# A change to a kernel

A Trainium2 kernel in Tile for eight cores. Each change is traced through the code before it is run; then its result is given, and at the end why.

## The inputs

From the reference program:

~~~python
kernel_name = 'mk_cond_seq_d2_seqx_r4_d7d582'
~~~

The reference program's inputs, by name, type and shape, before any split over the cores:

~~~text
x: bfloat16 [2, 1024, 256]
cond_1024: bfloat16 [2, 256]
L0_cond_W_mod: bfloat16 [256, 1536]
L0_cond_b_mod: bfloat16 [1536]
L0_cond_W_qkv: bfloat16 [256, 3072]
L0_cond_W_out: bfloat16 [1024, 256]
L0_cond_b_out: bfloat16 [256]
L0_cond_W1: bfloat16 [256, 1024]
L0_cond_b1: bfloat16 [1024]
L0_cond_W2: bfloat16 [1024, 256]
L0_cond_b2: bfloat16 [256]
L1_cond_norm_g: bfloat16 [256]
L1_cond_norm_b: bfloat16 [256]
L1_cond_Wq: bfloat16 [256, 256]
L1_cond_bq: bfloat16 [256]
L1_cond_Wk: bfloat16 [256, 256]
L1_cond_bk: bfloat16 [256]
L1_cond_Wv: bfloat16 [256, 256]
L1_cond_bv: bfloat16 [256]
L1_cond_emb_W: bfloat16 [256, 512]
L1_cond_emb_b: bfloat16 [512]
L1_cond_sn_g: bfloat16 [256]
L1_cond_sn_b: bfloat16 [256]
L1_cond_out_W: bfloat16 [256, 256]
L1_cond_out_b: bfloat16 [256]
~~~

## The kernel

This version passes the check below. Parts that the changes do not touch are left out, as marked.

~~~python
from contextlib import ExitStack
from concourse import bass, mybir
from concourse.libnrt import get_dma_mask_from_physical, logical_to_physical_core_id
from concourse.masks import make_identity
BF = mybir.dt.bfloat16
F32 = mybir.dt.float32
ALU = mybir.AluOpType
ACTF = mybir.ActivationFunctionType
AX = mybir.AxisListType
ET = mybir.EngineType
GROUP = [list(range(8))]
EPS = 1e-5
SET_LN_EXP, SET_GELU, SET_SILU = 6, 10, 18
SUM_LO, SUM_HI = 1e-22, 1e22
def input_shard_spec():
    return {"x": ("core_a", None, None), "cond_1024": ("core_a", None)}
def kernel(tc, ins, outs):
    nc = tc.nc
    with ExitStack() as ctx:
        const = ctx.enter_context(tc.sbuf_pool(name="const", bufs=1))
        wk = ctx.enter_context(tc.sbuf_pool(name="wk", bufs=2))
        ctx.enter_context(tc.manual_schedule())
        P = lambda shape, dt, name: const.tile(shape, dt, name=name)
        dma = nc.sync.dma_start
        def load_table(i):
            nc.scalar.add_instruction(mybir.InstLoadActFuncSet(
                name=nc.get_next_instruction_name(), engine=ET.Activation, act_func_set_id=i))
        RB = P([128, 3072], BF, "RB")
        cown = P([128, 256], BF, "cown")
        nc.gpsimd.memset(cown[:], 0.0)
        nc.gpsimd.dma_start(out=cown[0:1, :], in_=ins["cond_1024"][:, :])
        ident = P([128, 128], BF, "ident")
        make_identity(nc, ident[:])
        bm = P([128, 8], F32, "bm")
        nc.gpsimd.memset(bm[:], 1.0)
        nc.gpsimd.affine_select(out=bm[:], in_=bm[:], compare_op=ALU.is_ge, fill=0.0, base=0,
                                pattern=[[-16, 8]], channel_multiplier=1)
        nc.gpsimd.affine_select(out=bm[:], in_=bm[:], compare_op=ALU.is_ge, fill=0.0, base=15,
                                pattern=[[16, 8]], channel_multiplier=-1)
        nc.gpsimd.memset(RB[:], 0.0)
        xt = P([128, 2, 4, 256], BF, "xt")
        xv = ins["x"][0, :, :].rearrange("(g h p) f -> p h g f", p=128, h=2)
# ... lines 43 to 64 left out
        def load_bc(key, src):
            bcr[key] = P([128, 256], BF, "bc_" + key)
            dma(out=bcr[key][:], in_=src.to_broadcast([128, 256]))
# ... lines 68 to 104 left out
        def f_par():
            nc.vector.tensor_reduce(out=par[:], in_=bm[:].rearrange("p (a i) -> p i a", i=2), axis=AX.X, op=ALU.add)
        vv = P([128, 2, 8, 33], BF, "vv")
        nc.gpsimd.memset(vv[:, :, :, 32:33], 1.0)
        ots = [P([128, 8, 128], BF, f"ot{i}") for i in range(4)]
        for t in ots:
            nc.gpsimd.memset(t[:], 0.0)
        ga = [P([128, 8, 256], BF, f"ga{h}") for h in range(2)]
        b4_dve = (nc.vector.partition_id() // 4) * 4
        attn = ExitStack()
        ps = attn.enter_context(tc.psum_pool(name="ps", bufs=2))
        S_ = lambda shape=[128, 1024], dt=F32: ps.tile(shape, dt, name="s", tag="s", bufs=2)
        O_ = lambda: ps.tile([128, 2, 512], F32, name="o", tag="o", bufs=1)
        M_ = lambda shape=[128, 512], dt=F32: ps.tile(shape, dt, name="m", tag="m", bufs=2)
        mm = nc.tensor.matmul
        wu = S_()[:, 0:512]
        def warm(n):
            for _ in range(n):
                mm(wu, lhsT=zero[:, 0:128], rhs=zero[:], start=True, stop=True)
# ... lines 124 to 127 left out
        def colmm(out, r, off, first):
            mm(out, lhsT=r[:, off:off + 128], rhs=ones128[:, 0:1], start=first, stop=True, skip_group_check=True)
# ... lines 130 to 134 left out
        def stats(h, gs):
            st = wk.tile([128, 4, 6], F32, name="st")
            for g in gs:
                nc.vector.bn_stats(out=st[:, g, :], in_=xt[:, h, g, :])
            for g in gs:
                nc.vector.bn_aggr(out=mv[:, h, g, :], in_=st[:, g, :])
        def rstd(h):
            nc.scalar.activation(out=rs[:, h, :], in_=mv[:, h, :, 1], func=ACTF.Ln, bias=epsc[:])
            nc.scalar.activation(out=rs[:, h, :], in_=rs[:, h, :], func=ACTF.Exp, scale=-0.5)
        stats(0, [2, 3])
        stats(0, [0, 1])
# ... lines 146 to 149 left out
        se = wk.tile([128, 2], F32, name="se")
        sc_own = P([128, 2], BF, "sc_own")
        rstd(0)
        stats(1, [0])
        nc.vector.tensor_scalar(out=se[:], in0=pc, scalar1=-1.0, scalar2=80.0, op0=ALU.mult, op1=ALU.min)
        nc.scalar.activation(out=se[:], in_=se[:], func=ACTF.Exp)
        warm(4)
        def neg_mr(h):
            nc.vector.scalar_tensor_tensor(out=nmr[:, h, :], in0=mv[:, h, :, 0], scalar=-1.0, in1=rs[:, h, :],
                                           op0=ALU.mult, op1=ALU.mult)
        def norm_dve(h, g):
            nc.vector.tensor_scalar(out=xn[:, h, g, :], in0=xt[:, h, g, :], scalar1=mv[:, h, g, 0:1],
                                    scalar2=rs[:, h, g:g + 1], op0=ALU.subtract, op1=ALU.mult)
        def norm_act(h, g):
            nc.scalar.activation(out=xn[:, h, g, :], in_=xt[:, h, g, :], func=ACTF.Identity,
                                 scale=rs[:, h, g:g + 1], bias=nmr[:, h, g:g + 1])
        scB = P([128, 2, 128], BF, "scB")
        neg_mr(0)
# ... lines 168 to 172 left out
        norm_dve(0, 2)
        nc.vector.tensor_tensor(out=sc_own[:], in0=pc, in1=se[:], op=ALU.mult)
        stats(1, [1])
        pm = pct[:, 1, 0:4]
# ... lines 177 to 185 left out
        def transp(h, c, t):
            for g in range(4):
                nc.tensor.transpose(t[:, g * 128:(g + 1) * 128], xn[:, h, g, c * 128:(c + 1) * 128], ident[:])
        def modulate(h, c, t, eng):
            o = xnT[:, c, h * 512:(h + 1) * 512]
            if eng == "d":
                nc.vector.tensor_scalar(out=o, in0=t[:, 0:512], scalar1=modc[:, 2 + c:3 + c], scalar2=modc[:, c:c + 1],
                                        op0=ALU.mult, op1=ALU.add)
            else:
                nc.scalar.activation(out=o, in_=t[:, 0:512], func=ACTF.Identity, scale=modc[:, 2 + c:3 + c],
                                     bias=modc[:, c:c + 1])
        tE = [M_([128, 512], BF), M_([128, 512], BF)]
        for c in range(2):
            transp(0, c, tE[c])
        stats(1, [2])
        def modpart(c, lo, hi, eng):
            o = xnT[:, c, lo:hi]
            if eng == "d":
                nc.vector.tensor_scalar(out=o, in0=tE[c][:, lo:hi], scalar1=modc[:, 2 + c:3 + c],
                                        scalar2=modc[:, c:c + 1], op0=ALU.mult, op1=ALU.add)
            else:
                nc.scalar.activation(out=o, in_=tE[c][:, lo:hi], func=ACTF.Identity, scale=modc[:, 2 + c:3 + c],
                                     bias=modc[:, c:c + 1])
        modpart(0, 0, 512, "d")
        modpart(1, 0, 512, "a")
        stats(1, [3])
        ve = wk.tile([128, 4], F32, name="ve4")
        nc.vector.tensor_scalar(out=ve[:], in0=mv[:, 1, :, 1], scalar1=EPS, scalar2=None, op0=ALU.add)
        nc.gpsimd.tensor_tensor(out=rs[:, 1, :], in0=ve[:], in1=mhalf[:, 0:1].to_broadcast([128, 4]), op=ALU.pow)
        QT = [P([128, 1024], BF, f"QT{p}") for p in range(2)]
        KT = [P([128, 1024], BF, f"KT{p}") for p in range(2)]
        V = P([128, 8, 4, 65], BF, "V")
        nc.gpsimd.memset(V[:, :, :, 64:65], 1.0)
        steps = {}
        def qk(p, s, h, eng="d", part=None):
            key = ("qk", p, s, h)
            if part != 1:
                steps[key] = M_()
            t = steps[key]
            for c in range(2) if part is None else (part,):
# ... lines 226 to 229 left out
            dst = (QT if s == 0 else KT)[p][:, h * 512:(h + 1) * 512]
            if eng == "a":
                nc.scalar.copy(out=dst, in_=t[:])
            else:
                nc.vector.tensor_copy(out=dst, in_=t[:])
        def vtile(t2, part=None):
            if part != 1:
                steps[t2] = M_()
            t = steps[t2]
            for i in range(2) if part is None else (part,):
                for c in range(2):
                    mm(t[:, i * 256:(i + 1) * 256], lhsT=xnT[:, c, (t2 * 2 + i) * 128:(t2 * 2 + i + 1) * 128],
                       rhs=wqkv[:, 2, c, :], start=(c == 0), stop=(c == 1))
            if part == 0:
                return
            nc.vector.tensor_copy(out=V[:, t2 * 2:t2 * 2 + 2, :, 0:64],
                                  in_=t[:].rearrange("p (a h d) -> p a h d", a=2, h=4))
# ... lines 247 to 252 left out
        NU = len(units)
# ... lines 254 to 256 left out
        def emit_s(u):
            h, p, kt = units[u]
            s = S_()
            for e in range(2):
                r = slice(e * 64, (e + 1) * 64)
                mm(s[:, e * 512:(e + 1) * 512], lhsT=KT[p][r, kt * 128:(kt + 1) * 128],
                   rhs=QT[p][r, h * 512:(h + 1) * 512], start=True, stop=True)
            st_s[u] = s
        def emit_exp(u):
            pe = wk.tile([128, 1024], BF, name="pexp", bufs=5)
            nc.scalar.activation(out=pe[:], in_=st_s.pop(u)[:], func=ACTF.Exp, scale=0.125)
            st_p[u] = pe
        def emit_pv(u):
            h, p, kt = units[u]
            if kt == 0:
                acc[(h, p)] = O_()
            o = acc[(h, p)][:, :, 0:260].rearrange("q e (c d) -> q e c d", c=4)
            for e in range(2):
                for c in range(4):
                    mm(o[:, e, c, :], lhsT=st_p[u][:, e * 512 + c * 128:e * 512 + (c + 1) * 128],
                       rhs=V[:, kt, p * 2 + e, :], start=(kt == 0 and c == 0), stop=(kt == 7), skip_group_check=True)
        rall = P([128, 4, 2, 4], F32, "rall")
        def emit_norm(hp):
            o = acc.pop(hp)[:, :, 0:260].rearrange("q e (c d) -> q e c d", c=4)
            r = rall[:, hp[0] * 2 + hp[1], :, :]
            nc.vector.reciprocal(out=r, in_=o[:, :, :, 64])
            on = wk.tile([128, 4, 2, 64], BF, name="on")
            nc.vector.tensor_tensor(out=on[:].rearrange("q c e d -> q e c d"), in0=o[:, :, :, 0:64],
                                    in1=r.unsqueeze(3).to_broadcast([128, 2, 4, 64]), op=ALU.mult)
            return on
        def emit_send(hp, on, dve=(), guard=None):
            t = M_([128, 4, 128], BF)
            for c in range(4):
                nc.tensor.transpose(t[:, c, :], on[:, c, :, :].rearrange("q e d -> q (e d)"), ident[:])
# ... lines 291 to 304 left out
        def f_odd_tr():
            ts = [M_([128, 512], BF) for _ in range(2)]
            for c in range(2):
                transp(1, c, ts[c])
            for c in range(2):
                modulate(1, c, ts[c], "d")
        cols = P([128, 24], F32, "cols")
        colA = P([128, 2], F32, "colA")
        colB = P([128, 2], F32, "colB")
        scm = P([128, 2], F32, "scm")
        colt = {}
        def f_cols0(t):
            for j in range(4):
                colmm(t[:, j:j + 1], bmod, 768 + j * 128, j == 0)
                for c in range(2):
                    mm(t[:, j:j + 1], lhsT=wmod2[:, c, 256 + j * 128:384 + j * 128], rhs=sc_own[:, c:c + 1],
                       start=False, stop=True, skip_group_check=True)
        def f_cols0_ev(t):
            nc.vector.tensor_copy(out=cols[:, 8:10], in_=t[:, 0:2])
            nc.vector.tensor_scalar(out=scm[:], in0=t[:, 2:4], scalar1=1.0, scalar2=None, op0=ALU.add)
        def f_cols1(t):
            first = True
            for i, nm in enumerate(("L1_cond_norm_g", "L1_cond_norm_b", "L1_cond_sn_g", "L1_cond_sn_b")):
                for c in range(2):
                    colmm(t[:, i * 2 + c:i * 2 + c + 1], rows[nm], c * 128, first)
                    first = False
            for j in range(4):
                colmm(t[:, 8 + j:9 + j], rows["L1_cond_emb_b"], j * 128, False)
                for c in range(2):
                    mm(t[:, 8 + j:9 + j], lhsT=embw[:, c, j * 128:j * 128 + 128], rhs=sc_own[:, c:c + 1],
                       start=False, stop=True, skip_group_check=True)
        def f_cols1_ev(t):
            nc.vector.tensor_copy(out=cols[:, 0:8], in_=t[:, 0:8])
            nc.vector.tensor_copy(out=cols[:, 12:16], in_=t[:, 8:12])
            s1p = wk.tile([128, 2], F32, name="s1p")
            nc.vector.tensor_scalar(out=s1p[:], in0=cols[:, 12:14], scalar1=1.0, scalar2=None, op0=ALU.add)
            nc.vector.tensor_tensor(out=colA[:], in0=s1p[:], in1=cols[:, 4:6], op=ALU.mult)
            nc.vector.tensor_tensor(out=colB[:], in0=s1p[:], in1=cols[:, 6:8], op=ALU.mult)
            nc.vector.tensor_tensor(out=colB[:], in0=colB[:], in1=cols[:, 14:16], op=ALU.add)
        brows = {k: v[:] for k, v in bcr.items()}
        gmr = P([128, 2, 256], BF, "gmrows")
        def f_scB():
            nc.vector.tensor_copy(out=scB[:], in_=sc_own[:].unsqueeze(2).to_broadcast([128, 2, 128]))
        def f_brow(i):
            off, k = ((0, "gmsa"), (768, "gmlp"))[i]
            t = M_([128, 256])
            for c in range(2):
                mm(t[:], lhsT=scB[:, c, :], rhs=wmod2[:, c, off:off + 256], start=(c == 0), stop=(c == 1))
            nc.vector.tensor_tensor(out=gmr[:, i, :], in0=t[:], in1=brows["b_" + k], op=ALU.add)
            brows[k] = gmr[:, i, :]
        def f_memga():
            for t in ga:
                nc.gpsimd.memset(t[:], 0.0)
        woutb = P([128, 8, 256], BF, "woutb")
        w2b = P([128, 8, 256], BF, "w2b")
# ... lines 360 to 363 left out
        def f_fold_wout(q):
            sl = slice(q * 4, q * 4 + 4)
            nc.vector.tensor_tensor(out=woutb[:, sl, :], in0=wout[:, sl, :],
                                    in1=brows["gmsa"].unsqueeze(1).to_broadcast([128, 4, 256]), op=ALU.mult)
        def f_fold_w2(q):
            sl = slice(q * 4, q * 4 + 4)
            nc.vector.tensor_tensor(out=w2b[:, sl, :], in0=w2[:, sl, :],
                                    in1=brows["gmlp"].unsqueeze(1).to_broadcast([128, 4, 256]), op=ALU.mult)
        def f_resA():
            tmp = wk.tile([128, 256], F32, name="gbo")
            nc.gpsimd.tensor_tensor(out=tmp[:], in0=brows["gmsa"], in1=brows["b_out"], op=ALU.mult)
            nc.gpsimd.tensor_tensor(out=res0[:], in0=xown[:], in1=tmp[:].unsqueeze(1).to_broadcast([128, 2, 256]),
                                    op=ALU.add)
        def f_resB():
            nc.gpsimd.tensor_tensor(out=gb2[:], in0=brows["gmlp"], in1=brows["b2"], op=ALU.mult)
            nc.gpsimd.tensor_tensor(out=gob[:], in0=brows["gate"], in1=brows["out_b"], op=ALU.mult)
        def f_fold_ow():
            nc.gpsimd.tensor_tensor(out=owb[:], in0=lw["out_W"][:],
                                    in1=brows["gate"].unsqueeze(1).to_broadcast([128, 2, 256]), op=ALU.mult)
        x1 = P([128, 2, 256], F32, "x1")
        x2 = P([128, 2, 256], F32, "x2")
        res1 = P([128, 2, 256], F32, "res1")
        res2 = P([128, 2, 256], F32, "res2")
        hT = P([128, 2, 2, 128], BF, "hT")
        gT = P([128, 2, 8, 128], BF, "gT")
        lnv = {}
        def outproj(h, t, ps_=(0, 1)):
            for p in ps_:
                for g in range(4):
                    mm(t[:, 0:256], lhsT=OTr[(h, p)][:, bass.ds(b4_pe + g, 1), :].rearrange("p a j -> p (a j)"),
                       rhs=woutb[:, g * 2 + p, :], start=(p == 0 and g == 0), stop=(p == 1 and g == 3))
        def ln_stats(key, srcs, eng="a", mid=lambda: None):
            n = len(srcs)
            st = wk.tile([128, n, 6], F32, name="lst", bufs=4)
            if key not in lnv:
                lnv[key] = P([128, n, 2], F32, "lmv" + key), P([128, n], F32, "lrs" + key)
            m, r = lnv[key]
            for i, src in enumerate(srcs):
                nc.vector.bn_stats(out=st[:, i, :], in_=src)
            mid()
            for i in range(n):
                nc.vector.bn_aggr(out=m[:, i, :], in_=st[:, i, :])
            if eng == "p":
                ve = wk.tile([128, n], F32, name="lve", bufs=4)
                nc.vector.tensor_scalar(out=ve[:], in0=m[:, :, 1], scalar1=EPS, scalar2=None, op0=ALU.add)
                nc.gpsimd.tensor_tensor(out=r[:], in0=ve[:], in1=mhalf[:, 0:n], op=ALU.pow)
        def ln_rstd(key):
            m, r = lnv[key]
            nc.scalar.activation(out=r[:], in_=m[:, :, 1], func=ACTF.Ln, bias=epsc[:])
            nc.scalar.activation(out=r[:], in_=r[:], func=ACTF.Exp, scale=-0.5)
        def ln_apply(key, src, i=0):
            m, r = lnv[key]
            o = wk.tile([128, 256], BF, name="lno", bufs=4)
            nc.vector.tensor_scalar(out=o[:], in0=src, scalar1=m[:, i, 0:1], scalar2=r[:, i:i + 1], op0=ALU.subtract,
                                    op1=ALU.mult)
            return o
        def transpose2(o, t):
            for c in range(2):
                nc.tensor.transpose(t[:, c, :], o[:, c * 128:(c + 1) * 128], ident[:])
        def evac2(dst, t, sc, sh):
            for c in range(2):
                nc.vector.tensor_scalar(out=dst[:, c, :], in0=t[:, c, :], scalar1=sc[:, c:c + 1],
                                        scalar2=sh[:, c:c + 1], op0=ALU.mult, op1=ALU.add)
        def ff1_bias(t, half):
            for i in range(4):
                k = half * 4 + i
                mm(t[:, i * 128:(i + 1) * 128], lhsT=rows["L0_cond_b1"][:, k * 128:(k + 1) * 128], rhs=ones128[:],
                   start=(i == 0), stop=False, skip_group_check=True)
        def ff1(t, half, h, cs=(0, 1)):
            for i in range(4):
                k = half * 4 + i
                for c in cs:
                    mm(t[:, i * 128:(i + 1) * 128], lhsT=w1[:, c, k * 128:(k + 1) * 128], rhs=hT[:, h, c, :],
                       start=False, stop=(c == 1), skip_group_check=True)
        fl = P([128, 1], F32, "fl")
# ... lines 439 to 441 left out
        def g_local():
            c = wk.tile([128, 32], F32, name="gc")
            ra = rall[:].rearrange("q i e c -> q (i e c)")
            nc.vector.tensor_scalar(out=c[:], in0=ra, scalar1=1.0 / SUM_HI, scalar2=1.0 / SUM_LO, op0=ALU.max, op1=ALU.min)
            nc.vector.tensor_tensor(out=c[:], in0=c[:], in1=ra, op=ALU.is_equal)
            nc.vector.tensor_reduce(out=fl[:], in_=c[:], axis=AX.X, op=ALU.add)
        gct = P([128, 1], BF, "gct")
        def g_red():
            nc.vector.tensor_reduce(out=gct[:], in_=fg[:, :, 0], axis=AX.X, op=ALU.min)
        def g_flag(t):
            mm(t, lhsT=ones128[:], rhs=gct[:], start=True, stop=True)
        def g_int(t):
            nc.vector.tensor_scalar(out=slowi[:], in0=t, scalar1=32.0 * 128 - 0.5, scalar2=None, op0=ALU.is_lt)
        def g_load():
            gt["rv"] = nc.values_load(slowi[0:1, 0:1], engines=(ET.PE, ET.Activation, ET.DVE, ET.Pool, ET.SP), min_val=0,
                                      max_val=1, skip_runtime_bounds_check_because="written as 0 or 1 by a comparison")
        t0 = {}
        def f_t0_op(p):
            if p == 0:
                t0["po"] = M_([128, 256])
            outproj(0, t0["po"], (p,))
            if p == 1:
                nc.vector.tensor_tensor(out=x1[:, 0, :], in0=t0["po"][:], in1=res0[:, 0, :], op=ALU.add)
                ln_stats("l2_0", [x1[:, 0, :]], "p")
        def f_t0_apply():
            t0["o"] = ln_apply("l2_0", x1[:, 0, :])
        fill = {u: [] for u in range(NU + 1)}
        post = {u: [] for u in range(NU + 1)}
# ... lines 470 to 515 left out
        load_table(SET_GELU)
        colt0 = S_()
        pf0 = S_()
        def warma(n, t):
            for _ in range(n):
                mm(t[:, 0:512], lhsT=zero[:, 0:128], rhs=zero[:], start=True, stop=True)
        f_cols0(colt0)
        warma(1, pf0)
        t0t = ps.tile([128, 2, 128], BF, name="o", tag="o", bufs=1)
        emit_send(*pend, dve=[f_t0_apply], guard=lambda: (f_cols0_ev(colt0), g_local()))
        transpose2(t0["o"], t0t)
        for c in range(2):
            nc.scalar.activation(out=hT[:, 0, c, :], in_=t0t[:, c, :], func=ACTF.Identity, scale=scm[:, c:c + 1],
                                 bias=cols[:, 8 + c:9 + c])
        colt = M_()
        f_cols1(colt)
        f_cols1_ev(colt)
# ... lines 533 to 535 left out
        for half in range(2):
            ff1(pf0[:, half * 512:(half + 1) * 512], half, 0)
        nc.scalar.activation(out=gT[:, 0, :, :].rearrange("p a b -> p (a b)"), in_=pf0[:], func=ACTF.Gelu)
        nc.gpsimd.tensor_tensor(out=res1[:, 0, :], in0=x1[:, 0, :], in1=gb2[:], op=ALU.add)
        f_fold_ow()
        def ff2(h, t, ks=range(8)):
            for k in ks:
                mm(t[:], lhsT=gT[:, h, k, :], rhs=w2b[:, k, :], start=(k == 0), stop=(k == 7))
        xT2 = P([128, 2, 2, 128], BF, "xT2")
        ek = P([128, 2, 256], BF, "ek")
        qn = P([128, 2, 256], BF, "qn")
        qT = P([128, 2, 2, 128], BF, "qT")
        cx = P([128, 2, 2, 18], F32, "cx")
        gx = P([128, 8, 2, 36], F32, "gx")
        def l3_tr(h, t=None):
            o = ln_apply(f"l3_{h}", x2[:, h, :])
            t = t or T_([128, 2, 128], BF)
            transpose2(o, t)
            return t
        def l3_ev(h, t):
            evac2(xT2[:, h, :, :], t, cols[:, 0:2], cols[:, 2:4])
        def k_mm(h):
            pk = T_([128, 2, 128])
            for o in range(2):
                for c in range(2):
                    mm(pk[:, o, :], lhsT=lw["Wk"][:, c, o * 128:(o + 1) * 128], rhs=xT2[:, h, c, :],
                       start=(c == 0), stop=(c == 1))
            return pk
        def k_max(h, pk):
            nm = wk.tile([128, 2], BF, name="nm")
            nc.vector.tensor_reduce(out=nm[:], in_=pk[:], axis=AX.X, op=ALU.max, negate=True)
            dg = wk.tile([128, 2, 128], BF, name="dg")
            nc.vector.tensor_tensor(out=dg[:], in0=ident[:].unsqueeze(1).to_broadcast([128, 2, 128]),
                                    in1=nm[:].unsqueeze(2).to_broadcast([128, 2, 128]), op=ALU.mult)
            nc.vector.tensor_copy(out=cx[:, h, :, 17], in_=nm[:])
            return dg
        def kv_mm(h):
            pkt, pvt = T_([128, 256]), T_([128, 256])
            for c in range(2):
                mm(pkt[:], lhsT=xT2[:, h, c, :], rhs=lw["Wk"][:, c, :], start=(c == 0), stop=False,
                   skip_group_check=True)
            for c in range(2):
                mm(pvt[:], lhsT=xT2[:, h, c, :], rhs=lw["Wv"][:, c, :], start=(c == 0), stop=(c == 1))
            return pkt, pvt
        def k_shift(pkt, dg):
            for o in range(2):
                mm(pkt[:, o * 128:(o + 1) * 128], lhsT=ones128[:], rhs=dg[:, o, :], start=False, stop=(o == 1),
                   skip_group_check=True)
        def v_copy(h, t):
            nc.scalar.copy(out=vv[:, h, :, 0:32], in_=t[:].rearrange("p (a n) -> p a n", a=8))
        def ctx_mm(h):
            t = T_([128, 2, 33])
            for o in range(2):
                for j in range(4):
                    mm(t[j * 32:(j + 1) * 32, o, :], lhsT=ek[:, h, o * 128 + j * 32:o * 128 + (j + 1) * 32],
                       rhs=vv[:, h, o * 4 + j, :], start=(o == 0), stop=True, skip_group_check=True)
            return t
        def ctx_pack(h, t):
            tmp = wk.tile([128, 2, 16], F32, name="cxm")
            nc.vector.tensor_scalar(out=tmp[:], in0=t[:, :, 16:32], scalar1=par[:, 1:2], scalar2=None, op0=ALU.mult)
            nc.vector.tensor_copy(out=cx[:, h, :, 16:17], in_=t[:, :, 32:33])
            nc.vector.scalar_tensor_tensor(out=cx[:, h, :, 0:16], in0=t[:, :, 0:16], scalar=par[:, 0:1], in1=tmp[:],
                                           op0=ALU.mult, op1=ALU.add)
        def ctx_send(h):
            with tc.collective(replica_groups=GROUP, shared_outs=[gx[:, :, h, :]], sems=1) as cc:
                inc = cc.remote_dma_broadcast_einops(gx[:, :, h, :], cx[:, h, :, :].rearrange("p o n -> p (o n)"),
                                                     remote_sem=cc.sems[0], repeat="R p f -> S p R f")
                cc.wait_inc(cc.sems[0], inc, acquire=[gx[:, :, h, :]])
        def q_mm(h):
            t = T_([128, 256])
            mm(t[:], lhsT=ones128[:], rhs=rows["L1_cond_bq"], start=True, stop=False)
            for c in range(2):
                mm(t[:], lhsT=xT2[:, h, c, :], rhs=lw["Wq"][:, c, :], start=False, stop=(c == 1))
            return t
        bc16 = lambda t: t[:].unsqueeze(2).to_broadcast([128, 16, 16])
        def q_sub(t):
            qm = wk.tile([128, 16], F32, name="qm")
            qs = wk.tile([128, 256], F32, name="qs")
            v3 = t[:].rearrange("p (h d) -> p h d", h=16)
            nc.vector.tensor_reduce(out=qm[:], in_=v3, axis=AX.X, op=ALU.max)
            nc.vector.tensor_tensor(out=qs[:].rearrange("p (h d) -> p h d", h=16), in0=v3, in1=bc16(qm), op=ALU.subtract)
            return qs
        def q_fin(h, qs):
            qd = wk.tile([128, 16], F32, name="qd")
            s3 = qs[:].rearrange("p (h d) -> p h d", h=16)
            nc.vector.tensor_reduce(out=qd[:], in_=s3, axis=AX.X, op=ALU.add)
            nc.vector.reciprocal(out=qd[:], in_=qd[:])
            nc.vector.tensor_tensor(out=qn[:, h, :].rearrange("p (h d) -> p h d", h=16), in0=s3, in1=bc16(qd), op=ALU.mult)
        def q_tr(h):
            t = T_([128, 2, 128], BF)
            transpose2(qn[:, h, :], t)
            nc.vector.tensor_copy(out=qT[:, h, :, :], in_=t[:])
        def safe_attention():
            load_table(SET_LN_EXP)
            res = P([128, 2, 8, 128], BF, "slow")
            with tc.For_i(0, 8, 1) as hp:
                tq = M_([128, 2, 128])
                for h in range(2):
                    for c in range(2):
                        mm(tq[:, h, :], lhsT=wall[:, c, bass.ds(hp * 128, 128)],
                           rhs=xnT[:, c, bass.ds(gidx_pe * 128 + h * 512, 128)], start=(c == 0), stop=(c == 1))
                q2 = wk.tile([128, 2, 128], BF, name="q2", bufs=1)
                nc.vector.tensor_copy(out=q2[:], in_=tq[:])
                k2 = wk.tile([128, 1024], BF, name="k2", bufs=1)
                v2 = wk.tile([128, 8, 128], BF, name="v2", bufs=1)
                for n in range(2):
                    tk = S_()[:, 0:512]
                    for c in range(2):
                        mm(tk, lhsT=wall[:, c, bass.ds(hp * 128 + 1024, 128)],
                           rhs=xnT[:, c, n * 512:(n + 1) * 512], start=(c == 0), stop=(c == 1))
                    nc.vector.tensor_copy(out=k2[:, n * 512:(n + 1) * 512], in_=tk)
                    tv = S_()[:, 0:512].rearrange("q (a b) -> q a b", a=4)
                    for i in range(4):
                        for c in range(2):
                            mm(tv[:, i, :], lhsT=xnT[:, c, (n * 4 + i) * 128:(n * 4 + i + 1) * 128],
                               rhs=wall[:, c, bass.ds(hp * 128 + 2048, 128)], start=(c == 0), stop=(c == 1))
                    nc.vector.tensor_copy(out=v2[:, n * 4:n * 4 + 4, :], in_=tv)
                with tc.For_i(0, 2, 1) as h:
                    q3 = wk.tile([128, 128], BF, name="q3", bufs=1)
                    nc.vector.tensor_copy(out=q3[:], in_=q2[:, bass.ds(h, 1), :].rearrange("q a b -> q (a b)"))
                    on2 = wk.tile([128, 128], BF, name="on2", bufs=1)
                    for e in range(2):
                        r = slice(e * 64, (e + 1) * 64)
                        nm = wk.tile([128, 6], F32, name="snm")
                        s_ = S_()
                        s2 = [s_[:, n * 512:(n + 1) * 512] for n in range(2)]
                        for n in range(2):
                            mm(s2[n], lhsT=q3[r, :],
                               rhs=k2[r, n * 512:(n + 1) * 512], start=True, stop=True)
                            nc.vector.tensor_reduce(out=nm[:, n:n + 1], in_=s2[n], axis=AX.X, op=ALU.max)
                        nc.vector.tensor_scalar(out=nm[:, 2:3], in0=nm[:, 0:1], scalar1=nm[:, 1:2], scalar2=-0.125,
                                                op0=ALU.max, op1=ALU.mult)
                        pr = wk.tile([128, 1024], BF, name="pexp", bufs=5)
                        for n in range(2):
                            nc.scalar.activation(out=pr[:, n * 512:(n + 1) * 512], in_=s2[n], func=ACTF.Exp, scale=0.125,
                                                 bias=nm[:, 2:3], accum_out=nm[:, 3 + n:4 + n])
                        tt = M_([128, 8, 128], BF)
                        for n in range(8):
                            nc.tensor.transpose(tt[:, n, :], pr[:, n * 128:(n + 1) * 128], ident[:])
                        pT = wk.tile([128, 8, 128], BF, name="pT2", bufs=1)
                        nc.vector.tensor_copy(out=pT[:], in_=tt[:])
                        to = M_([128, 64])
                        for n in range(8):
                            mm(to[:], lhsT=pT[:, n, :], rhs=v2[:, n, r], start=(n == 0), stop=(n == 7))
                        nc.vector.tensor_tensor(out=nm[:, 5:6], in0=nm[:, 3:4], in1=nm[:, 4:5], op=ALU.add)
                        nc.vector.reciprocal(out=nm[:, 5:6], in_=nm[:, 5:6])
                        nc.vector.tensor_scalar(out=on2[:, r], in0=to[:], scalar1=nm[:, 5:6], scalar2=None, op0=ALU.mult)
                    to = M_([128, 128], BF)
                    nc.tensor.transpose(to[:], on2[:], ident[:])
                    nc.vector.tensor_copy(out=res[:, bass.ds(h, 1), bass.ds(hp, 1), :].rearrange("q a b c -> q (a b c)"),
                                          in_=to[:])
            with tc.For_i(0, 2, 1) as h:
                one = lambda t: t[:, bass.ds(h, 1), :].rearrange("q a b -> q (a b)")
                po = M_([128, 256])
                for k in range(8):
                    mm(po[:], lhsT=res[:, bass.ds(h, 1), k, :].rearrange("q a b -> q (a b)"), rhs=woutb[:, k, :],
                       start=(k == 0), stop=(k == 7))
                nc.vector.tensor_tensor(out=one(x1), in0=po[:], in1=one(res0), op=ALU.add)
                nc.gpsimd.tensor_tensor(out=one(res1), in0=one(x1), in1=gb2[:], op=ALU.add)
                ln_stats("s2", [one(x1)], "p")
                o = ln_apply("s2", one(x1))
                t = M_([128, 2, 128], BF)
                transpose2(o, t)
                for c in range(2):
                    nc.vector.tensor_scalar(out=hT[:, bass.ds(h, 1), c, :].rearrange("q a b -> q (a b)"), in0=t[:, c, :],
                                            scalar1=scm[:, c:c + 1], scalar2=cols[:, 8 + c:9 + c], op0=ALU.mult, op1=ALU.add)
            load_table(SET_GELU)
            with tc.For_i(0, 8, 1) as k:
                t = M_([128, 2, 128])
                mm(t[:], lhsT=rows["L0_cond_b1"][:, bass.ds(k * 128, 128)], rhs=ones128[:].unsqueeze(1).to_broadcast([128, 2, 128]),
                   start=True, stop=False)
                for c in range(2):
                    mm(t[:], lhsT=w1[:, c, bass.ds(k * 128, 128)], rhs=hT[:, :, c, :], start=False, stop=(c == 1))
                nc.scalar.activation(out=gT[:, :, bass.ds(k, 1), :].rearrange("q h a b -> q h (a b)"), in_=t[:], func=ACTF.Gelu)
            t = M_([128, 256])
            ff2(0, t)
            nc.vector.tensor_tensor(out=x2[:, 0, :], in0=t[:], in1=res1[:, 0, :], op=ALU.add)
            ln_stats("l2_1", [x1[:, 1, :]], "p")
        po1 = S_()[:, 0:256]
        pfo = O_()
        pf = [pfo[:, half, :] for half in range(2)]
        outproj(1, po1, (0,))
        for _ in range(2):
            mm(pf[0], lhsT=zero[:, 0:128], rhs=zero[:], start=True, stop=True)
        outproj(1, po1, (1,))
        py0, tfl = M_([128, 256]), M_([128, 1])
        ff2(0, py0)
        nc.vector.tensor_tensor(out=x1[:, 1, :], in0=po1, in1=res0[:, 1, :], op=ALU.add)
        ln_stats("l2_1", [x1[:, 1, :]], "p", mid=g_red)
        g_flag(tfl[:])
        g_int(tfl[:])
        for half in range(2):
            ff1_bias(pf[half], half)
        nc.vector.tensor_tensor(out=x2[:, 0, :], in0=py0[:], in1=res1[:, 0, :], op=ALU.add)
        g_load()
        with tc.If(gt["rv"] > 0, preferred_fallthrough_block=False):
            safe_attention()
        t21, t30 = M_([128, 2, 128], BF), M_([128, 2, 128], BF)
        o = ln_apply("l2_1", x1[:, 1, :])
        wt = S_()
        def warm3(n):
            for _ in range(n):
                mm(wt[:, 0:512], lhsT=zero[:, 0:128], rhs=zero[:], start=True, stop=True)
        warm3(4)
        transpose2(o, t21)
        warm3(1)
        def ev_h1():
            evac2(hT[:, 1, :, :], t21, scm, cols[:, 8:10])
        ln_stats("l3_0", [x2[:, 0, :]], "p", mid=ev_h1)
        nc.gpsimd.tensor_tensor(out=res1[:, 1, :], in0=x1[:, 1, :], in1=gb2[:], op=ALU.add)
        nc.gpsimd.tensor_tensor(out=res2[:, 0, :], in0=x2[:, 0, :], in1=gob[:], op=ALU.add)
        for c in range(2):
            for half in range(2):
                ff1(pf[half], half, 1, (c,))
        for half in range(2):
            nc.scalar.activation(out=gT[:, 1, half * 4:half * 4 + 4, :].rearrange("p a b -> p (a b)"), in_=pf[half],
                                 func=ACTF.Gelu)
        l3_tr(0, t30)
        l3_ev(0, t30)
        attn.close()
        tp = ctx.enter_context(tc.psum_pool(name="tp", bufs=1, reuse_waits="tile"))
        T_ = lambda shape=[128, 512], dt=F32: tp.tile(shape, dt, name="t", tag="t", bufs=7)
        wt = tp.tile([128, 512], F32, name="wt", tag="wt", bufs=1)
        def warm2(n):
            for _ in range(n):
                mm(wt[:], lhsT=zero[:, 0:128], rhs=zero[:], start=True, stop=True)
        load_table(SET_LN_EXP)
        py1 = T_([128, 256])
        ff2(1, py1)
        nc.vector.tensor_tensor(out=x2[:, 1, :], in0=py1[:], in1=res1[:, 1, :], op=ALU.add)
        ln_stats("l3_1", [x2[:, 1, :]])
        ln_rstd("l3_1")
        nc.gpsimd.tensor_tensor(out=res2[:, 1, :], in0=x2[:, 1, :], in1=gob[:], op=ALU.add)
        pk0 = k_mm(0)
        pkt0, pvt0 = kv_mm(0)
        pq0 = q_mm(0)
        dg0 = k_max(0, pk0)
        k_shift(pkt0, dg0)
        t31 = l3_tr(1)
        v_copy(0, pvt0)
        nc.scalar.activation(out=ek[:, 0, :], in_=pkt0[:], func=ACTF.Exp)
        l3_ev(1, t31)
        cp0 = ctx_mm(0)
        qs0 = q_sub(pq0)
        pk1 = k_mm(1)
        pkt1, pvt1 = kv_mm(1)
        dg1 = k_max(1, pk1)
        v_copy(1, pvt1)
        k_shift(pkt1, dg1)
        nc.scalar.activation(out=ek[:, 1, :], in_=pkt1[:], func=ACTF.Exp)
        nc.scalar.activation(out=qs0[:], in_=qs0[:], func=ACTF.Exp)
        ctx_pack(0, cp0)
        ctx_send(0)
        pq1 = q_mm(1)
        cp1 = ctx_mm(1)
        ctx_pack(1, cp1)
        ctx_send(1)
        qs1 = q_sub(pq1)
        nc.scalar.activation(out=qs1[:], in_=qs1[:], func=ACTF.Exp)
        q_fin(0, qs0)
        q_fin(1, qs1)
        q_tr(0)
        q_tr(1)
        pyy = [T_([128, 256]) for _ in range(2)]
        for h in range(2):
            mm(pyy[h][:], lhsT=ones128[:], rhs=rows["L1_cond_bv"], start=True, stop=False, skip_group_check=True)
        g8 = gx[:, bass.ds(b4_dve, 4), :, :].rearrange("p r t (o n) -> p (r t) o n", o=2)
        gm = wk.tile([128, 2], F32, name="gm")
        nc.vector.tensor_reduce(out=gm[:], in_=g8[:, :, :, 17].rearrange("p r o -> p o r"), axis=AX.X, op=ALU.min)
        wr = wk.tile([128, 8, 2], F32, name="wr")
        nc.vector.tensor_tensor(out=wr[:], in0=gm[:].unsqueeze(1).to_broadcast([128, 8, 2]), in1=g8[:, :, :, 17],
                                op=ALU.subtract)
        nc.scalar.activation(out=wr[:], in_=wr[:], func=ACTF.Exp)
        load_table(SET_SILU)
        wx = wk.tile([128, 2, 17, 8], F32, name="wx")
        nc.vector.tensor_tensor(out=wx[:].rearrange("p o n r -> p r o n"), in0=g8[:, :, :, 0:17],
                                in1=wr[:].unsqueeze(3).to_broadcast([128, 8, 2, 17]), op=ALU.mult)
        cs = wk.tile([128, 2, 17], F32, name="cs")
        nc.vector.tensor_reduce(out=cs[:], in_=wx[:], axis=AX.X, op=ALU.add)
        rc = wk.tile([128, 2], F32, name="rc")
        nc.vector.reciprocal(out=rc[:], in_=cs[:, :, 16])
        BD = P([128, 2, 8, 16], BF, "BD")
        for o in range(2):
            nc.vector.scalar_tensor_tensor(out=BD[:, o, :, :], in0=cs[:, o, 0:16].unsqueeze(1).to_broadcast([128, 8, 16]),
                                           scalar=rc[:, o:o + 1], in1=bm[:].unsqueeze(2).to_broadcast([128, 8, 16]),
                                           op0=ALU.mult, op1=ALU.mult)
        for h in range(2):
            for o in range(2):
                mm(pyy[h][:, o * 128:(o + 1) * 128], lhsT=qT[:, h, o, :], rhs=BD[:, o, :, :].rearrange("p h l -> p (h l)"),
                   start=False, stop=(o == 1), skip_group_check=True)
        tY = [T_([128, 2, 128], BF) for _ in range(2)]
        ln_stats("l4", [pyy[0][:], pyy[1][:]], "p")
        m4, r4 = lnv["l4"]
        nm4 = wk.tile([128, 1], F32, name="nm4")
        nc.vector.scalar_tensor_tensor(out=nm4[:], in0=m4[:, 1, 0:1], scalar=-1.0, in1=r4[:, 1:2], op0=ALU.mult, op1=ALU.mult)
        for h in range(2):
            if h == 0:
                o = ln_apply("l4", pyy[h][:], h)
            else:
                o = wk.tile([128, 256], BF, name="lno", bufs=4)
                nc.scalar.activation(out=o[:], in_=pyy[h][:], func=ACTF.Identity, scale=r4[:, 1:2], bias=nm4[:])
            for c in range(2):
                nc.tensor.transpose(tY[h][:, c, :], o[:, c * 128:(c + 1) * 128], ident[:])
        sT = P([128, 2, 2, 128], BF, "sT")
        for h in range(2):
            for c in range(2):
                nc.scalar.activation(out=sT[:, c, h, :], in_=tY[h][:, c, :], func=ACTF.Silu, scale=colA[:, c:c + 1],
                                     bias=colB[:, c:c + 1])
        og = P([128, 2, 256], BF, "og")
        outv = outs[0][:, :, :].rearrange("b (g h p) f -> h p (b g) f", p=128, h=2)
        pz = [T_([128, 256]) for _ in range(2)]
        for h in range(2):
            for c in range(2):
                mm(pz[h][:], lhsT=sT[:, c, h, :], rhs=owb[:, c, :], start=(c == 0), stop=(c == 1))
            nc.vector.tensor_tensor(out=og[:, h, :], in0=pz[h][:], in1=res2[:, h, :], op=ALU.add)
        with tc.collective(replica_groups=GROUP, shared_outs=[ga[0][:], ga[1][:]], sems=2) as cc:
            for arm in tc.SwitchCoreId([ET.Pool], n=128):
                me = arm.logical % 8
                base = arm.logical - me
                dst = logical_to_physical_core_id(base)
                src = logical_to_physical_core_id(arm.logical)
                mask = get_dma_mask_from_physical(src, dst)
                for h in range(2):
                    cc.remote_dma(ga[h][:, me, :], og[:, h, :], remote_sem=cc.sems[h], pid=dst % 8,
# ... lines 860 to 868 left out
~~~

## The check

Each version is built for the chip and then run in the instruction-level simulator with its race detector on. The run must end, and the outputs must be finite and agree with the reference within bounds. A version can fail by a data race, a semaphore race, a deadlock, NaN or inf, wrong values, a read of memory that it has not written, or a refusal by the build. The simulator fills memory that was never written with NaN and refuses most reads of bytes that still belong to an earlier tile. Tile gives a tile its slot at its first write; tiles of one tag take their slots in the order in which the code first writes them, while other ready work may be reordered; a deadlock over slots is found when the kernel is built.

## Change 1, to the kernel above

~~~diff
--- before.py
+++ after.py
@@ -615,21 +615,21 @@
             nc.vector.tensor_reduce(out=qm[:], in_=v3, axis=AX.X, op=ALU.max)
             nc.vector.tensor_tensor(out=qs[:].rearrange("p (h d) -> p h d", h=16), in0=v3, in1=bc16(qm), op=ALU.subtract)
             return qs
-        def q_fin(h, qs):
+        def q_fin(h, qs, eng):
             qd = wk.tile([128, 16], F32, name="qd")
             s3 = qs[:].rearrange("p (h d) -> p h d", h=16)
             nc.vector.tensor_reduce(out=qd[:], in_=s3, axis=AX.X, op=ALU.add)
             nc.vector.reciprocal(out=qd[:], in_=qd[:])
-            nc.vector.tensor_tensor(out=qn[:, h, :].rearrange("p (h d) -> p h d", h=16), in0=s3, in1=bc16(qd), op=ALU.mult)
+            eng.tensor_tensor(out=qn[:, h, :].rearrange("p (h d) -> p h d", h=16), in0=s3, in1=bc16(qd), op=ALU.mult)
         def q_tr(h):
             t = T_([128, 2, 128], BF)
             transpose2(qn[:, h, :], t)
-            nc.vector.tensor_copy(out=qT[:, h, :, :], in_=t[:])
+            nc.scalar.copy(out=qT[:, h, :, :], in_=t[:])
         def safe_attention():
             load_table(SET_LN_EXP)
             res = P([128, 2, 8, 128], BF, "slow")
             with tc.For_i(0, 8, 1) as hp:
-                tq = M_([128, 2, 128])
+                tq = S_([128, 2, 128])
                 for h in range(2):
                     for c in range(2):
                         mm(tq[:, h, :], lhsT=wall[:, c, bass.ds(hp * 128, 128)],
@@ -669,24 +669,24 @@
                         for n in range(2):
                             nc.scalar.activation(out=pr[:, n * 512:(n + 1) * 512], in_=s2[n], func=ACTF.Exp, scale=0.125,
                                                  bias=nm[:, 2:3], accum_out=nm[:, 3 + n:4 + n])
-                        tt = M_([128, 8, 128], BF)
+                        tt = S_([128, 8, 128], BF)
                         for n in range(8):
                             nc.tensor.transpose(tt[:, n, :], pr[:, n * 128:(n + 1) * 128], ident[:])
                         pT = wk.tile([128, 8, 128], BF, name="pT2", bufs=1)
                         nc.vector.tensor_copy(out=pT[:], in_=tt[:])
-                        to = M_([128, 64])
+                        to = S_([128, 64])
                         for n in range(8):
                             mm(to[:], lhsT=pT[:, n, :], rhs=v2[:, n, r], start=(n == 0), stop=(n == 7))
                         nc.vector.tensor_tensor(out=nm[:, 5:6], in0=nm[:, 3:4], in1=nm[:, 4:5], op=ALU.add)
                         nc.vector.reciprocal(out=nm[:, 5:6], in_=nm[:, 5:6])
                         nc.vector.tensor_scalar(out=on2[:, r], in0=to[:], scalar1=nm[:, 5:6], scalar2=None, op0=ALU.mult)
-                    to = M_([128, 128], BF)
+                    to = S_([128, 128], BF)
                     nc.tensor.transpose(to[:], on2[:], ident[:])
                     nc.vector.tensor_copy(out=res[:, bass.ds(h, 1), bass.ds(hp, 1), :].rearrange("q a b c -> q (a b c)"),
                                           in_=to[:])
             with tc.For_i(0, 2, 1) as h:
                 one = lambda t: t[:, bass.ds(h, 1), :].rearrange("q a b -> q (a b)")
-                po = M_([128, 256])
+                po = S_([128, 256])
                 for k in range(8):
                     mm(po[:], lhsT=res[:, bass.ds(h, 1), k, :].rearrange("q a b -> q (a b)"), rhs=woutb[:, k, :],
                        start=(k == 0), stop=(k == 7))
@@ -694,22 +694,20 @@
                 nc.gpsimd.tensor_tensor(out=one(res1), in0=one(x1), in1=gb2[:], op=ALU.add)
                 ln_stats("s2", [one(x1)], "p")
                 o = ln_apply("s2", one(x1))
-                t = M_([128, 2, 128], BF)
+                t = S_([128, 2, 128], BF)
                 transpose2(o, t)
                 for c in range(2):
                     nc.vector.tensor_scalar(out=hT[:, bass.ds(h, 1), c, :].rearrange("q a b -> q (a b)"), in0=t[:, c, :],
                                             scalar1=scm[:, c:c + 1], scalar2=cols[:, 8 + c:9 + c], op0=ALU.mult, op1=ALU.add)
             load_table(SET_GELU)
             with tc.For_i(0, 8, 1) as k:
-                t = M_([128, 2, 128])
+                t = S_([128, 2, 128])
                 mm(t[:], lhsT=rows["L0_cond_b1"][:, bass.ds(k * 128, 128)], rhs=ones128[:].unsqueeze(1).to_broadcast([128, 2, 128]),
                    start=True, stop=False)
                 for c in range(2):
                     mm(t[:], lhsT=w1[:, c, bass.ds(k * 128, 128)], rhs=hT[:, :, c, :], start=False, stop=(c == 1))
                 nc.scalar.activation(out=gT[:, :, bass.ds(k, 1), :].rearrange("q h a b -> q h (a b)"), in_=t[:], func=ACTF.Gelu)
-            t = M_([128, 256])
-            ff2(0, t)
-            nc.vector.tensor_tensor(out=x2[:, 0, :], in0=t[:], in1=res1[:, 0, :], op=ALU.add)
+            ff2(0, py0)
             ln_stats("l2_1", [x1[:, 1, :]], "p")
         po1 = S_()[:, 0:256]
         pfo = O_()
@@ -726,22 +724,21 @@
         g_int(tfl[:])
         for half in range(2):
             ff1_bias(pf[half], half)
-        nc.vector.tensor_tensor(out=x2[:, 0, :], in0=py0[:], in1=res1[:, 0, :], op=ALU.add)
         g_load()
         with tc.If(gt["rv"] > 0, preferred_fallthrough_block=False):
             safe_attention()
-        t21, t30 = M_([128, 2, 128], BF), M_([128, 2, 128], BF)
+        t21 = M_([128, 2, 128], BF)
         o = ln_apply("l2_1", x1[:, 1, :])
         wt = S_()
         def warm3(n):
             for _ in range(n):
                 mm(wt[:, 0:512], lhsT=zero[:, 0:128], rhs=zero[:], start=True, stop=True)
-        warm3(4)
         transpose2(o, t21)
-        warm3(1)
-        def ev_h1():
-            evac2(hT[:, 1, :, :], t21, scm, cols[:, 8:10])
-        ln_stats("l3_0", [x2[:, 0, :]], "p", mid=ev_h1)
+        warm3(2)
+        nc.vector.tensor_tensor(out=x2[:, 0, :], in0=py0[:], in1=res1[:, 0, :], op=ALU.add)
+        t30 = M_([128, 2, 128], BF)
+        evac2(hT[:, 1, :, :], t21, scm, cols[:, 8:10])
+        ln_stats("l3_0", [x2[:, 0, :]], "p")
         nc.gpsimd.tensor_tensor(out=res1[:, 1, :], in0=x1[:, 1, :], in1=gb2[:], op=ALU.add)
         nc.gpsimd.tensor_tensor(out=res2[:, 0, :], in0=x2[:, 0, :], in1=gob[:], op=ALU.add)
         for c in range(2):
@@ -776,12 +773,12 @@
         nc.scalar.activation(out=ek[:, 0, :], in_=pkt0[:], func=ACTF.Exp)
         l3_ev(1, t31)
         cp0 = ctx_mm(0)
-        qs0 = q_sub(pq0)
         pk1 = k_mm(1)
         pkt1, pvt1 = kv_mm(1)
         dg1 = k_max(1, pk1)
         v_copy(1, pvt1)
         k_shift(pkt1, dg1)
+        qs0 = q_sub(pq0)
         nc.scalar.activation(out=ek[:, 1, :], in_=pkt1[:], func=ACTF.Exp)
         nc.scalar.activation(out=qs0[:], in_=qs0[:], func=ACTF.Exp)
         ctx_pack(0, cp0)
@@ -792,8 +789,8 @@
         ctx_send(1)
         qs1 = q_sub(pq1)
         nc.scalar.activation(out=qs1[:], in_=qs1[:], func=ACTF.Exp)
-        q_fin(0, qs0)
-        q_fin(1, qs1)
+        q_fin(0, qs0, nc.gpsimd)
+        q_fin(1, qs1, nc.vector)
         q_tr(0)
         q_tr(1)
         pyy = [T_([128, 256]) for _ in range(2)]
@@ -819,21 +816,23 @@
             nc.vector.scalar_tensor_tensor(out=BD[:, o, :, :], in0=cs[:, o, 0:16].unsqueeze(1).to_broadcast([128, 8, 16]),
                                            scalar=rc[:, o:o + 1], in1=bm[:].unsqueeze(2).to_broadcast([128, 8, 16]),
                                            op0=ALU.mult, op1=ALU.mult)
-        for h in range(2):
-            for o in range(2):
+        for o in range(2):
+            for h in range(2):
                 mm(pyy[h][:, o * 128:(o + 1) * 128], lhsT=qT[:, h, o, :], rhs=BD[:, o, :, :].rearrange("p h l -> p (h l)"),
                    start=False, stop=(o == 1), skip_group_check=True)
         tY = [T_([128, 2, 128], BF) for _ in range(2)]
-        ln_stats("l4", [pyy[0][:], pyy[1][:]], "p")
-        m4, r4 = lnv["l4"]
+        for h in range(2):
+            ln_stats(f"l4_{h}", [pyy[h][:]], "p")
+        m4, r4 = lnv["l4_1"]
         nm4 = wk.tile([128, 1], F32, name="nm4")
-        nc.vector.scalar_tensor_tensor(out=nm4[:], in0=m4[:, 1, 0:1], scalar=-1.0, in1=r4[:, 1:2], op0=ALU.mult, op1=ALU.mult)
         for h in range(2):
             if h == 0:
-                o = ln_apply("l4", pyy[h][:], h)
+                o = ln_apply("l4_0", pyy[h][:])
+                nc.vector.scalar_tensor_tensor(out=nm4[:], in0=m4[:, 0, 0:1], scalar=-1.0, in1=r4[:], op0=ALU.mult,
+                                               op1=ALU.mult)
             else:
                 o = wk.tile([128, 256], BF, name="lno", bufs=4)
-                nc.scalar.activation(out=o[:], in_=pyy[h][:], func=ACTF.Identity, scale=r4[:, 1:2], bias=nm4[:])
+                nc.scalar.activation(out=o[:], in_=pyy[h][:], func=ACTF.Identity, scale=r4[:], bias=nm4[:])
             for c in range(2):
                 nc.tensor.transpose(tY[h][:, c, :], o[:, c * 128:(c + 1) * 128], ident[:])
         sT = P([128, 2, 2, 128], BF, "sT")
~~~

### Trace

1. Hunks, in order.
 a. `q_fin(h, qs, eng)`: the last multiply goes to a chosen engine. It touches qs, qd and qn (SBUF).
 b. `q_tr`: the evacuation of `t` (PSUM tag t) into qT moves from Vector to Scalar.
 c. `safe_attention`: tq, tt, both `to`, po and the two `t` tiles move from tag m to tag s. The last `t` and its x2 add go, and `ff2(0, py0)` replaces them.
 d. Before the If, the x2[:, 0] add is removed.
 e. After the If, `t30` is created later, `warm3(4)` and `warm3(1)` become `warm3(2)`, the x2 add lands here, and ev_h1 becomes a direct evac2.
 f. `q_sub(pq0)` moves behind `k_shift(pkt1, dg1)` (tag t).
 g. The call sites become `q_fin(0, qs0, nc.gpsimd)` and `q_fin(1, qs1, nc.vector)`.
 h. The pyy matmul loops swap o and h.
 i. The l4 statistics split into keys l4_0 and l4_1, with new indices into m4 and r4.

2. Hunks a and g. Is the multiply legal on GpSimd? Its operands are s3 (a view of qs, F32), bc16(qd) (F32 broadcast) and qn (BF). All come from `wk.tile` or `P`, so no operand is in PSUM. qd is finished by `nc.vector.reciprocal` and qs0 by the Exp on Scalar; both are tiles, so the cross-engine waits are generated. wk has bufs=2, and qd and qs each get two tiles here, so neither wraps onto a live one. qn[:, 0] and qn[:, 1] are disjoint. Could a Pool wait in `ctx_send` block this multiply for ever? Both sends read cx, which `ctx_pack` fills from cp0, cp1 and par, plus column 17 from k_max. Nothing there needs qn, so every core can send first. No cycle.

3. Hunk b. `nc.scalar.copy(out=qT[:, h, :, :], in_=t[:])` reads BF from PSUM and writes BF to SBUF. The Trainium skill (PSUM) lets ScalarE read any element-aligned dtype. The table is SET_LN_EXP at that point. The skill's ScalarE page says copy appears in every set, so the result does not depend on the later `load_table(SET_SILU)`. Scalar's order is Exp qs0, Exp qs1, copy, copy, Exp wr. Each copy needs transposes that need qn, and qn needs only the earlier Exps. Closed.

4. Hunk c, space. Tag s has 2 slots of [128,1024] F32 = 4096 bytes, two banks each. The largest newcomer, tt, is 8*128*2 = 2048 bytes, one bank. tq and the Gelu `t` are 1024 bytes, and po is 1024. The slot size is unchanged: s takes 4 banks, o takes 2 and m takes 2, totalling 8.

5. Hunk c, slots over loops. On entry po1 has been read by `in0=po1` of the x1 add and pf0 by the early Gelu, so both s slots can be free. Trip hp=0: tq takes slot 0 and q2 copies it. tk takes slot 1; tv takes slot 0 after q2's copy. For n=1, tk takes slot 1 after the k2 copy and tv takes slot 0 after the v2 copy. Inner loop, e=0: s_ takes one slot, read by the max reductions and both Exps. tt takes the other. `to` needs s_'s slot, and the Exps precede the transposes of pr, so it is free. e=1: s_ needs tt's slot, freed by the pT copy; tt needs `to`'s slot, freed by the on2 tensor_scalar; `to` then needs s_'s, freed by the Exps. The final `to` needs tt's, freed by pT. At most two are live at once.
 Does an odd count per trip matter at the back edge (7 in the inner body)? Each tile's last reader is inside its own trip, and the back edge is a full barrier, so both slots are free there. The middle and last trips are alike. In the h loop, po is read by the x1 add before `t` is transposed, and in the k loop each `t` is read by Gelu. No slot deadlock.

6. Hunk c, start flags. tq[:, 0] and tq[:, 1] share a bank with successive complete groups; the second start clears only bits of a group already finished. s2[0] and s2[1] lie in separate banks. Closed.

7. Hunks c, d and e: py0 live over the If. py0 and tfl hold the two m slots. Does anything inside the If still ask for m? Every `M_` in `safe_attention` is replaced or removed, so py0 keeps its slot without a circular wait. On the taken path `ff2(0, py0)` restarts with `start=(k == 0)` and overwrites all 256 columns from the new gT[:, 0], written by the k loop. On the other path py0 holds the earlier ff2. Then `x2[:, 0, :] = py0 + res1[:, 0, :]` runs after the join; res1[:, 0] is rewritten on the taken path from the new x1, else it holds the earlier gpsimd result. Both paths give the former value. Is x2[:, 0] read earlier? Its printed readers are ln_stats l3_0, res2 and l3_tr, all below the new add.
 As a Python name, py0 is assigned in `kernel` before the call, so the closure finds it. `t` in `safe_attention` is still local.

8. Hunk e, m slots. t21's first write is `transpose2(o, t21)`, which needs one m slot; tfl was last read by `g_int`, so its slot serves. t30's first write is `l3_tr(0, t30)`, after evac2 and the x2 add in code order. It can take py0's slot, whose last reader is that add on Vector. The add needs only PE's finished ff2 and gpsimd's res1. PE's ff1 needs hT[:, 1] from evac2, which needs t21, already written. No cycle.
 While Vector reads py0, PE may write wt (tag s) or pf (tag o), which are other banks. t21 is in the other m bank.
 evac2 gets the same arguments as ev_h1 had, and `mid` defaults to a no-op. wt is only written, never read.

9. Hunk f, tag t with 7 slots. First writes: py1, pk0, pkt0, pvt0, pq0, t31, cp0 fill them. pk1, pkt1, pvt1, pq1 and cp1 need five slots: those of py1 (read by the x2[:, 1] add), pk0 (k_max), pvt0 (v_copy), pkt0 (Exp) and t31 (l3_ev) can serve. pq0 now lives through k_shift(1), yet PE needs none of its space up to there; it is freed by q_sub, which now follows k_max(1) on Vector and comes before `q_mm(1)` in the code. For the two q_tr tiles, pyy, tY and pz there are the slots of pq0, cp0, pk1, pkt1, pvt1, pq1, cp1 and the first q_tr's, which is now released by Scalar's copy. All releases are earlier work. The Exp of qs0 still follows q_sub.

10. Hunk h. pyy[0] and pyy[1] are separate tiles in separate banks, both opened by the bias matmul with start=True over 256 columns. The later matmuls use start=False, so each of the four column blocks adds exactly once in any order.

11. Hunk i. Each ln_stats call has n=1, so m is [128,1,2] and r is [128,1]. Pool computes pow with mhalf[:, 0:1]. `ln_apply("l4_0", ...)` uses i=0. nm4 reads m4[:, 0, 0:1] and r4[:] of l4_1, both written by the second call, before the h=1 activation uses them. lst and lve have 4 bufs. The const growth is a few small vectors. All indices lie in range.

12. emit_send and the final collective are partly left out; no changed line touches them. No fault emerged. The riskiest new access is py0 staying live and being rewritten inside the If. It is closed by the removal of every `M_` request there, by `ff2(0, py0)` restarting its group, and by the x2 add preceding t30's first write. The forecast is a pass.

Verdict before the run: it passes the check (chance of passing: 88 in 100).

### Result

The version passed the check.

## Why change 1 passed

A near version deadlocked:

~~~text
concourse.bass_interp.DeadlockException: Deadlock detected!
Tile m_1062 (needed by I-1050, BassTileLoopBlock from kernel.py::631) is waiting for a slot of tag 'm' (without tag= or offset=, a tile's tag is its name) of pool 'ps' (bufs=2); only 1 of that tag's slots is held (by m_1010), but this control-flow block can't start until as many are free as its body uses.
If the tiles on a line above must be live at the same time, raise bufs= for their tag or give some of them another tag.
Core 0, ins I-1183, BassTileLoopBlock from kernel.py::687 deadlocked waiting for instruction I-1182, InstTensorCopy from kernel.py::685 to complete in instruction I-1183
[cut]
~~~

From that version to this one (the hunks that bear on the fault; one other is left out):

~~~diff
--- before.py
+++ after.py
@@ -630,5 +630,5 @@
             res = P([128, 2, 8, 128], BF, "slow")
             with tc.For_i(0, 8, 1) as hp:
-                tq = M_([128, 2, 128])
+                tq = S_([128, 2, 128])
                 for h in range(2):
                     for c in range(2):
@@ -670,10 +670,10 @@
                             nc.scalar.activation(out=pr[:, n * 512:(n + 1) * 512], in_=s2[n], func=ACTF.Exp, scale=0.125,
                                                  bias=nm[:, 2:3], accum_out=nm[:, 3 + n:4 + n])
-                        tt = M_([128, 8, 128], BF)
+                        tt = S_([128, 8, 128], BF)
                         for n in range(8):
                             nc.tensor.transpose(tt[:, n, :], pr[:, n * 128:(n + 1) * 128], ident[:])
                         pT = wk.tile([128, 8, 128], BF, name="pT2", bufs=1)
                         nc.vector.tensor_copy(out=pT[:], in_=tt[:])
-                        to = M_([128, 64])
+                        to = S_([128, 64])
                         for n in range(8):
                             mm(to[:], lhsT=pT[:, n, :], rhs=v2[:, n, r], start=(n == 0), stop=(n == 7))
@@ -681,5 +681,5 @@
                         nc.vector.reciprocal(out=nm[:, 5:6], in_=nm[:, 5:6])
                         nc.vector.tensor_scalar(out=on2[:, r], in0=to[:], scalar1=nm[:, 5:6], scalar2=None, op0=ALU.mult)
-                    to = M_([128, 128], BF)
+                    to = S_([128, 128], BF)
                     nc.tensor.transpose(to[:], on2[:], ident[:])
                     nc.vector.tensor_copy(out=res[:, bass.ds(h, 1), bass.ds(hp, 1), :].rearrange("q a b c -> q (a b c)"),
@@ -687,5 +687,5 @@
             with tc.For_i(0, 2, 1) as h:
                 one = lambda t: t[:, bass.ds(h, 1), :].rearrange("q a b -> q (a b)")
-                po = M_([128, 256])
+                po = S_([128, 256])
                 for k in range(8):
                     mm(po[:], lhsT=res[:, bass.ds(h, 1), k, :].rearrange("q a b -> q (a b)"), rhs=woutb[:, k, :],
@@ -695,5 +695,5 @@
                 ln_stats("s2", [one(x1)], "p")
                 o = ln_apply("s2", one(x1))
-                t = M_([128, 2, 128], BF)
+                t = S_([128, 2, 128], BF)
                 transpose2(o, t)
                 for c in range(2):
~~~

The riskiest place is `py0` staying live across the If. Its reader, the `x2[:, 0, :]` add, was moved below the join, so `py0` holds one of tag m's two slots while `safe_attention()` runs.

The message gives the deciding rule: a control-flow block "can't start until as many are free as its body uses". In the near version the hp loop still used `M_` for `tq`, `tt` and both `to`, so its body needed both m slots. The message says only one is held, by m_1010. That is likely `py0`, since the add that frees it stands after the If. The blocked instruction is the hp loop (I-1050), so the wait closes on itself.

Here those tiles use `S_`. Tag s can be free at entry: `po1` is read by the x1 add and `pf0` by the early Gelu. The later `po` and `t` also ask for two, so they would likely block too (not run). The Gelu loop's single `t` would fit the one free slot (not run).

The values hold on both paths, because `ff2(0, py0)` restarts with `start=(k == 0)` and the add follows the join.

In the earlier passing kernel the add stood before the If, releasing `py0` in time.

On a chip. No chip run of this version is shown, and a pass in the simulator leaves that open.

The trace in hindsight. The forecast was right. Step 7 decided it: with `py0` live over the If, it asked whether anything inside still requests m, and found every `M_` there replaced or removed. Step 5 completed it by finding both s slots free at entry and at most two live per trip; its count of 7 s tiles in the inner body recounts correctly (3 + 3 + 1). It tested slots tile by tile and did not state the block-level rule, which the message supplies, but its facts meet that rule. Step 12 set aside the left-out part of emit_send and the final collective, and no verdict rested on them. The pass settles the slot doubts of steps 8 and 9 for the build.

To carry over. When a change keeps a PSUM tile live across an If, count the slots of its tag that each loop inside the If uses. For a loop whose body uses no tile of that tag that already holds a slot, as with the near version's hp loop, the whole body's need must be free before that loop starts, not tile by tile.
